# Second and third adjacency sweeps re-cut: five raw slots, a shorter high-part ring and turned-tile ring, and a new piece order around the sweep boundary with its stop flags and loads

A Trainium2 kernel in raw Bass, reviewed for correctness before it was run.

## The reference

~~~python
import numpy as np
import jax
import jax.numpy as jnp
def _softmax(x, axis=-1):
    return jax.nn.softmax(x, axis=axis)
def _gelu(x):
    return jax.nn.gelu(x, approximate=True)
def _silu(x):
    return jax.nn.silu(x)
def _sigmoid(x):
    return jax.nn.sigmoid(x)
def _layernorm(x, axis=-1, eps=1e-05):
    m = jnp.mean(x, axis=axis, keepdims=True)
    v = jnp.var(x, axis=axis, keepdims=True)
    return (x - m) / jnp.sqrt(v + eps)
def _scatter_add(tgt, idx, src, axis=0):
    return tgt.at[idx].add(src)
def _segment_sum(src, seg, n):
    return jax.ops.segment_sum(src, seg, n)
kernel_name = 'mk_adj_preln_d2_adj_r2_643c5d'
def setup_inputs(seed: int=0):
    np.random.seed(seed)
    _w = jnp.asarray
    def _rec_inputs():
        import jax
        import jax.numpy as jnp
        _gk = jax.random.key(seed)
        x = -0.000929 + 1 * jax.random.normal(jax.random.fold_in(_gk, 1), (4096, 128), jnp.float32)
        _w = (1.0 + jnp.arange(4096, dtype=jnp.float32)) ** (-0.5)
        _w = _w / _w.mean()
        _pij = jnp.clip(0.00195312 * _w[:, None] * _w[None, :], 0.0, 1.0)
        _a = jax.random.uniform(jax.random.fold_in(_gk, 2), (4096, 4096)) < _pij
        _a = jnp.logical_or(_a, jnp.eye(4096, dtype=bool))
        _af = _a.astype(jnp.float32)
        _af = _af * jax.random.uniform(jax.random.fold_in(_gk, 3), (4096, 4096), jnp.float32, 0.05, 1)
        adj = _af
        return (x, adj)
    x, adj = _rec_inputs()
    def _L0_gnn_setup():
        import jax, jax.numpy as jnp
        import numpy as np
        N, E, D = (4096, 4096, 128)
        key = jax.random.key(seed)
        k1, k2 = jax.random.split(key)
        X = jax.random.normal(k1, (N, D), dtype=jnp.float32)
        H = jax.random.uniform(k2, (N, E), dtype=jnp.float32)
        return {'X': X, 'H': H}
    _L0_gnn_all = _L0_gnn_setup()
    _L0_gnn_in = {k: v for k, v in _L0_gnn_all.items() if k in ()}
    del _L0_gnn_all
    def _L1_gnn_setup():
        import jax, jax.numpy as jnp
        import numpy as np
        N = 8192
        U = 128
        AVG_DEGREE = 32
        key = jax.random.key(seed)
        kx, ka, kw = jax.random.split(key, 3)
        x = jax.random.normal(kx, (N, U), dtype=jnp.float32)
        adj = (jax.random.uniform(ka, (N, N)) < AVG_DEGREE / N).astype(jnp.float32)
        W = jax.random.normal(kw, (U, U), dtype=jnp.float32) * 0.05
        b = jnp.zeros((U,), dtype=jnp.float32)
        return {'x': x, 'adj': adj, 'W': W, 'b': b}
    _L1_gnn_all = _L1_gnn_setup()
    _L1_gnn_in = {k: v for k, v in _L1_gnn_all.items() if k in ('W', 'b')}
    del _L1_gnn_all
    return {'x': x, 'adj': adj, 'L1_gnn_W': _L1_gnn_in['W'], 'L1_gnn_b': _L1_gnn_in['b']}
def reference(x, adj, L1_gnn_W, L1_gnn_b):
    import jax
    import jax.numpy as jnp
    def _L0_gnn_ref(X, H):
        import jax, jax.numpy as jnp
        import numpy as np
        N, E, D = (4096, 4096, 128)
        msg = jnp.matmul(H.T, X)
        inv_deg = 1.0 / H.sum(axis=0)
        inv_deg = jnp.where(jnp.isinf(inv_deg), 0.0, inv_deg)
        return msg * inv_deg[:, None]
    def _L1_gnn_ref(x, adj, W, b):
        import jax, jax.numpy as jnp
        import numpy as np
        N = 8192
        U = 128
        AVG_DEGREE = 32
        adj = jax.lax.stop_gradient(adj)
        neigh1 = adj @ x
        x1 = jax.nn.swish(neigh1 @ W + b)
        neigh2 = adj @ x1
        x2 = jax.nn.swish(neigh2 @ W + b)
        return x2
    h = jnp.maximum(_layernorm(x, axis=-1), 0.0)
    x = x + _L0_gnn_ref(h, adj)
    h = jnp.maximum(_layernorm(x, axis=-1), 0.0)
    x = x + _L1_gnn_ref(h, adj, L1_gnn_W, L1_gnn_b)
    return x
_drawn_inputs = setup_inputs
def setup_inputs(seed=0):
    import zlib
    import numpy as np
    out = dict(_drawn_inputs(seed))
    spreads = {'L1_gnn_b': (0.0, 0.1)}
    factors = {}
    for name, (base, spread) in spreads.items():
        noise = np.random.default_rng([zlib.crc32(name.encode()), seed]).standard_normal(out[name].shape)
        drawn = base * np.exp(spread * noise) if base else spread * noise
        out[name] = jnp.asarray(drawn.astype(out[name].dtype))
    for name, factor in factors.items():
        out[name] = (out[name] * factor).astype(out[name].dtype)
    return out
~~~

## The kernel before

This version passed the check below.

~~~python
import concourse.bass as bass
from concourse import mybir
from contextlib import ExitStack
P = 128
N = 4096
NT = N // P
EPS = 1e-5
FLT_MAX = 3.4028234663852886e38
QUARTERS = 4
QC = N // QUARTERS
PAIRS = NT // 2
RAW1 = 5
RISE = 14
RING1 = 5
HEAD = ((0, 2), (2, 4), (4, 8), (8, 16), (16, 24), (24, 32))
HEAD_PAIRS = (0, 0, 1, 3, 5, 7)
WHOLE1 = (0, 1, 4, 7, 10, 13, 15)
WHOLE1_LAST = (0, 1, 4, 7, 10, 12, 13, 14, 15)
WHOLE1_FIRST = (0, 1, 2, 3, 4, 5, 7, 8, 10, 13, 15)
LATE_ROWS = (2, 3, 5, 8)
SPLIT_ROWS = (6, 9, 11, 12, 14) + LATE_ROWS
SB = 32
BC = QC // (P // SB)
GROUP = 512
GB = GROUP // SB
GROUPS = N // GROUP
UC = 2
QU = 4
QT = QU * UC
WHOLE3 = (0, 5, 10, 15)
DVE_EVEN, DVE_ODD = (3, 13), (3, 8, 13)
DVE_LAG = 3
SPLIT3 = tuple(j for j in range(QUARTERS * QU) if j not in WHOLE3)
RAW3 = 4
TURN = 9
TURN_OFF = 4
REST_LAG = 2
RING3 = 6
RING_OFF = 2
ORDER = (0, 1, 2, 3, 4, 5, 6, 7, 7, 6, 0, 1, 2, 3, 4, 5)
FIRST = ((0, 0), (0, 1), (0, 2), (1, 0), (1, 1), (1, 2), (0, 3), (1, 3))
PIECES = FIRST + tuple((n, q) for n in range(2, 2 * GROUPS) for q in range(QUARTERS))
SWEEP2 = GROUPS * QUARTERS
UNITS3 = QU * len(PIECES)
EARLY3 = (60, 61, 62, 63)
AHEAD3 = (1, 2)
PIECE0_AT = (44, 46, 50, 53)
PIECE0_ORDER = (0, 2, 1, 3)
COPY_FROM = 6
KEPT = range(SWEEP2, SWEEP2 + RAW3)
SP_BLOCKS, ACT_BLOCKS = (0, 1), (2, 3)
STORE_ORDER = (0, 2, 1, 3)
def build(nc, x_in, adj, w_in, b_in, out):
    f32, f32r = mybir.dt.float32, mybir.dt.float32r
    ALU, ACT = mybir.AluOpType, mybir.ActivationFunctionType
    x_tiles = x_in.rearrange("(t p) d -> p t d", p=P)
    adj_tiles = adj.rearrange("(t p) c -> p t c", p=P)
    adj_blocks = adj.rearrange("(t p) c -> p t c", p=SB)
    nodes = "(q b m c) d -> q b c m d"
    out_nodes = out.rearrange(nodes, q=QUARTERS, b=P // SB, m=QT, c=SB)
    ctx = ExitStack()
    with ctx:
        def sb(name, shape, dt=f32, into=ctx):
            return into.enter_context(nc.sbuf_tensor(name, shape, dt))
        def ps(name, shape):
            return ctx.enter_context(nc.psum_tensor(name, shape, f32))
        def sem(name):
            return ctx.enter_context(nc.semaphore(name))
        x = sb("x", [P, NT, P])
        ident = sb("ident", [P, P])
        ones = sb("ones", [P, 2])
        consts = sb("consts", [P, 3])
        f2_hi = sb("f2_hi", [P, UC * len(SPLIT3), P], f32r)
        f2_lo = sb("f2_lo", [P, UC * len(SPLIT3), P], f32r)
        f2_w = sb("f2_w", [P, UC * len(WHOLE3), P])
        stats = sb("stats", [P, 16, 6])
        mv = sb("mv", [P, NT, 2])
        norm = sb("norm", [P, 4, NT])
        deg, inv_deg = sb("deg", [P, QT]), sb("inv_deg", [P, QT])
        sweep1, sweep2, whole_tiles = ExitStack(), ExitStack(), ExitStack()
        u = sb("u", [P, QT - UC, P], into=sweep1)
        degs = sb("degs", [P, QC], into=sweep1)
        msgT = sb("msgT", [P, QC], into=sweep1)
        h = sb("h", [P, NT, P], into=sweep1)
        room = sb("room", [P, 256], into=sweep1)
        raw1 = sb("raw1", [P, RAW1, 2, QC], into=sweep1)
        h_hi = sb("h_hi", [P, 2 * len(SPLIT_ROWS), P], f32r, into=sweep1)
        h_lo = sb("h_lo", [P, 2 * len(SPLIT_ROWS), P], f32r, into=sweep1)
        a_hi = sb("a_hi", [P, RING1, QC], f32r, into=sweep1)
        a_lo = sb("a_lo", [P, RING1, QC], f32r, into=sweep1)
        early = sb("early", [P, TURN - TURN_OFF, UC, GROUP], into=sweep1)
        x_rows = sb("x_rows", [P, NT, P], into=sweep1)
        sweep1.close()
        f3_hi = sb("f3_hi", [P, UC * len(SPLIT3), P], f32r, into=sweep2)
        f3_lo = sb("f3_lo", [P, UC * len(SPLIT3), P], f32r, into=sweep2)
        f3_w = sb("f3_w", [P, UC * len(WHOLE3), P], into=sweep2)
        raw3 = {3: sb("raw3_3", [P, GB, BC], into=sweep2)}
        nT = sb("nT", [P, QC], into=sweep2)
        zs = sb("zs", [P, QT, P], into=sweep2)
        w = sb("w", [P, P], into=sweep2)
        bias = sb("bias", [P, P], into=sweep2)
        at_hi = sb("at_hi", [P, RING3, UC, GROUP], f32r, into=sweep2)
        for n in (1, 2):
            raw3[n] = sb(f"raw3_{n}", [P, GB, BC], into=sweep2)
        spare = sb("spare", [P, 256], into=sweep2)
        turned = sb("turned", [P, TURN, UC, GROUP], into=whole_tiles)
        whole_tiles.close()
        at_lo = sb("at_lo", [P, TURN, UC, GROUP], f32r, into=sweep2)
        raw3[0] = sb("raw3_0", [P, GB, BC], into=sweep2)
        sweep2.close()
        m_ps = ps("m_ps", [P, QC])
        dg = ps("dg", [P, 2, QC])
        tp = ps("tp", [P, 2, 512])
        x_loaded = [sem(f"x_loaded{b}") for b in range(len(HEAD))]
        nodes_copied = sem("nodes_copied")
        w_loaded, b_loaded = sem("w_loaded"), sem("b_loaded")
        consts_set, consts_ready = sem("consts_set"), sem("consts_ready")
        raw1_loaded = [sem(f"raw1_loaded{n}") for n in range(RAW1)]
        mv_ready = sem("mv_ready")
        norm_ready = sem("norm_ready")
        h_ready = sem("h_ready")
        h_lo_ready = sem("h_lo_ready")
        late_rounded = sem("late_rounded")
        hi1_done, lo1_done = sem("hi1_done"), sem("lo1_done")
        deg_added = sem("deg_added")
        degs_half, degs_ready = sem("degs_half"), sem("degs_ready")
        main1_done, rest1_done = sem("main1_done"), sem("rest1_done")
        half_done = sem("half_done")
        msgT_copied = sem("msgT_copied")
        msg_turned = sem("msg_turned")
        inv_ready = sem("inv_ready")
        u_ready = sem("u_ready")
        relu_done = sem("relu_done")
        h2_ready = sem("h2_ready")
        dve_step, act_step, pool_step = sem("dve_step"), sem("act_step"), sem("pool_step")
        raw3_loaded = [sem(f"raw3_loaded{n}") for n in range(RAW3)]
        t3_done = sem("t3_done")
        hi3_done = sem("hi3_done")
        lo3_pool, lo3_dve = sem("lo3_pool"), sem("lo3_dve")
        main3_done, rest3_done = sem("main3_done"), sem("rest3_done")
        n_copied = sem("n_copied")
        xw_done = sem("xw_done")
        z_ready = sem("z_ready")
        x1_split, x1_ready = sem("x1_split"), sem("x1_ready")
        silu_done = sem("silu_done")
        y_ready = sem("y_ready")
        y_out = sem("y_out")
        block = ctx.enter_context(nc.Block())
        def whole1(v):
            return v % PAIRS in {0: WHOLE1_FIRST, QUARTERS - 1: WHOLE1_LAST}.get(v // PAIRS, WHOLE1)
        splits1 = [v for v in range(QUARTERS * PAIRS) if not whole1(v)]
        def split1(v):
            return splits1.index(v)
        def split_before(v):
            return sum(s < v for s in splits1)
        def whole3(unit):
            return PIECES[unit // QU][1] * QU + unit % QU in WHOLE3
        splits3 = [unit for unit in range(UNITS3) if not whole3(unit)]
        def split3(unit):
            return splits3.index(unit)
        def by_dve(unit):
            n, q = PIECES[unit // QU]
            return q * QU + unit % QU in (DVE_ODD if n % 2 else DVE_EVEN)
        def wait_lo3(eng, unit):
            mine = [s for s in splits3 if by_dve(s) == by_dve(unit)]
            eng.wait_ge(lo3_dve if by_dve(unit) else lo3_pool, mine.index(unit) + 1)
        def lo3(eng, unit):
            s = split3(unit)
            eng.wait_ge(hi3_done, s + 1)
            return eng.tensor_tensor(at_lo[:, place(unit)], turned_tile(unit), at_hi[:, ring3(s)].bitcast(f32),
                                     ALU.subtract)
        def place(unit):
            return (unit + TURN_OFF) % TURN
        def ring3(s):
            return (s + RING_OFF) % RING3
        def turned_tile(unit):
            if by_dve(unit):
                return dg[:, 1, :].rearrange("p (m r) -> p m r", m=UC)
            return turned[:, place(unit)]
        def last_unit(n):
            return max(QU * i + QU - 1 for i in range(len(PIECES)) if PIECES[i][0] == n)
        def first_unit(n):
            return min(QU * i for i in range(len(PIECES)) if PIECES[i][0] == n)
        def piece_loads(i):
            return i // RAW3 + (1 if i < SWEEP2 else 0)
        def pair_of(n):
            return n // 2
        def group_after(unit, later, hurried):
            ends = [n for n in range(2 * GROUPS) if last_unit(n) == unit - (hurried if n == GROUPS - 1 else later)]
            return ends[0] if ends else None
        def compact(tiles, kind):
            return UC * kind.index(tiles // UC) + tiles % UC
        def split_tiles(q):
            return sum(UC for j in SPLIT3 if j < q * QU)
        def turned_free(eng, unit):
            back = unit - TURN
            if back >= 0:
                if whole3(back):
                    eng.wait_ge(main3_done, back + 1)
                else:
                    eng.wait_ge(rest3_done, split3(back) + 1)
            elif place(unit) < TURN_OFF:
                eng.wait_ge(rest1_done, len(splits1))
            if by_dve(unit):
                earlier = [s for s in splits3 if by_dve(s) and s < unit]
                if earlier:
                    wait_lo3(eng, earlier[-1])
                else:
                    eng.wait_ge(degs_ready, QUARTERS)
        def raw3_free(eng, i):
            if i == 0:
                eng.wait_ge(h_ready, NT)
                eng.wait_ge(nodes_copied, QUARTERS * (P // SB))
            elif i in (1, 2):
                eng.wait_ge(main1_done, splits1[-1] + 1)
                eng.wait_ge(lo1_done, 2 * len(splits1))
                eng.wait_ge(rest1_done, len(splits1))
            elif i == 3:
                eng.wait_ge(main1_done, QUARTERS * PAIRS - 2)
                eng.wait_ge(deg_added, QUARTERS * PAIRS - 2)
            elif i >= RAW3:
                eng.wait_ge(t3_done, QU * (i - RAW3 + 1))
        def load3(eng, i, blocks):
            n, q = PIECES[i]
            rows = slice(ORDER[n] * GB, (ORDER[n] + 1) * GB)
            raw3_free(eng, i)
            for b in blocks:
                eng.dma_start(raw3[i % RAW3][b * SB:(b + 1) * SB],
                              adj_blocks[:, rows, q * QC + b * BC:q * QC + (b + 1) * BC])\
                   .then_inc(raw3_loaded[i % RAW3], 16)
        def parts(r):
            return (0, 1) if r == GROUPS - 1 else (0,)
        def tiles(r, part):
            n = QT // len(parts(r))
            return slice(part * n, (part + 1) * n)
        def m_tiles(r, part):
            return m_ps[:, :].rearrange("p (t d) -> p t d", d=P)[:, tiles(r, part)]
        def store(eng, r, part, blocks):
            q, m = ORDER[2 * r] // 2, tiles(r, part)
            eng.wait_ge(y_ready, r - QUARTERS + part + 1)
            for b in blocks:
                eng.dma_start(out_nodes[q, b][:, m], x[b * SB:(b + 1) * SB, q * QT:(q + 1) * QT][:, m])\
                   .then_inc(y_out, 16)
        def head_parts(v):
            return [b for b in range(len(HEAD)) if HEAD_PAIRS[b] == v]
        def turned_nodes(dst, half=None):
            blocks = slice(0, P // SB) if half is None else slice(2 * half, 2 * half + 2)
            return dst.rearrange("p (m b c) -> p b m c", b=P // SB, c=SB)[:, blocks]
        def natural(src):
            return src.rearrange("p (b m c) -> p b m c", m=QT, c=SB)
        @block.sync
        def _(sp):
            def load1(v):
                q, k = v // PAIRS, v % PAIRS
                if v >= RAW1:
                    back = v - RAW1
                    sp.wait_ge(deg_added, back + 1)
                    if whole1(back):
                        sp.wait_ge(main1_done, back + 1)
                    else:
                        sp.wait_ge(lo1_done, 2 * split1(back) + 2)
                sp.dma_start(raw1[:, v % RAW1], adj_tiles[:, 2 * k:2 * k + 2, q * QC:(q + 1) * QC])\
                  .then_inc(raw1_loaded[v % RAW1], 16)
            for v in range(QUARTERS * PAIRS):
                for b in head_parts(v):
                    lo, hi = HEAD[b]
                    sp.dma_start(x_rows[:, lo:hi], x_tiles[:, lo:hi]).then_inc(x_loaded[b], 16)
                load1(v)
            for i in range(1, len(PIECES)):
                if i not in KEPT:
                    load3(sp, i, SP_BLOCKS)
            for r in range(QUARTERS, GROUPS - 1):
                store(sp, r, 0, STORE_ORDER)
            for part in parts(GROUPS - 1):
                store(sp, GROUPS - 1, part, SP_BLOCKS)
            sp.wait_ge(y_out, 16 * (P // SB) * sum(len(parts(n)) for n in range(QUARTERS, GROUPS)))
        @block.tensor
        def _(pe):
            def main1(v, half):
                q, k = v // PAIRS, v % PAIRS
                cols = slice(half * 512, (half + 1) * 512)
                acc = m_ps[:, cols]
                if half == 0:
                    pe.wait_ge(raw1_loaded[v % RAW1], 16 * (v // RAW1 + 1))
                    if whole1(v):
                        pe.wait_ge(h_ready, 2 * k + 2)
                    else:
                        pe.wait_ge(h_lo_ready, SPLIT_ROWS.index(k) + 1)
                if k == 0 and q > 0:
                    pe.wait_ge(msgT_copied, 2 * (q - 1) + half + 1)
                for i in range(2):
                    first = k == 0 and i == 0
                    if whole1(v):
                        last = k == PAIRS - 1 and i == 1 and whole1(v - 1)
                        mm = pe.matmul(acc, h[:, 2 * k + i], raw1[:, v % RAW1, i, cols], start=first, stop=last)
                    else:
                        r, s = 2 * SPLIT_ROWS.index(k) + i, 2 * split1(v) + i
                        if half == 0:
                            pe.wait_ge(hi1_done, s + 1)
                        pe.matmul(acc, h_hi[:, r], a_hi[:, s % RING1, cols], start=first, stop=False)
                        mm = pe.matmul(acc, h_lo[:, r], a_hi[:, s % RING1, cols], start=False, stop=False)
                if half == 1:
                    mm.then_inc(main1_done, 1)
                elif k == PAIRS - 1 and whole1(v - 1):
                    mm.then_inc(half_done, 1)
            def rest1(v, half):
                k = v % PAIRS
                cols = slice(half * 512, (half + 1) * 512)
                for i in range(2):
                    r, s = 2 * SPLIT_ROWS.index(k) + i, 2 * split1(v) + i
                    if half == 0:
                        pe.wait_ge(lo1_done, s + 1)
                    mm = pe.matmul(m_ps[:, cols], h_hi[:, r], a_lo[:, s % RING1, cols], start=False,
                                   stop=k == PAIRS - 2 and i == 1)
                if half == 0 and k == PAIRS - 2:
                    mm.then_inc(half_done, 1)
                if half == 1:
                    mm.then_inc(rest1_done, 1)
            def pair1(v):
                before = v % PAIRS > 0 and not whole1(v - 1)
                if v % PAIRS == PAIRS - 1:
                    for half in range(2):
                        main1(v, half)
                        if before:
                            rest1(v - 1, half)
                else:
                    main1(v, 0)
                    main1(v, 1)
                    if before:
                        rest1(v - 1, 0)
                        rest1(v - 1, 1)
            def turn_message(q, part):
                if part == 0:
                    pe.wait_ge(degs_ready, q + 1)
                    pe.wait_ge(u_ready, 2 * q)
                    for m in range(QT):
                        mm = pe.matmul(tp[:, 1, m:m + 1], degs[:, m * P:(m + 1) * P],
                                       ones[:, 0:1], start=True, stop=True)
                    mm.then_inc(msg_turned, 1)
                    pe.wait_ge(msgT_copied, 2 * q + 2)
                else:
                    pe.wait_ge(inv_ready, q + 1)
                for m in range(QT // 2):
                    t = part * (QT // 2) + m
                    mm = pe.transpose(tp[:, part, m * P:(m + 1) * P], msgT[:, t * P:(t + 1) * P], ident[:, :])
                mm.then_inc(msg_turned, 1)
            def main3(unit):
                n, q = PIECES[unit // QU]
                j = q * QU + unit % QU
                f_hi, f_lo, f_w = (f2_hi, f2_lo, f2_w) if n < GROUPS else (f3_hi, f3_lo, f3_w)
                acc = dg[:, 0, (n % 2) * 512:(n % 2 + 1) * 512]
                first = unit == first_unit(n)
                if first and n < 2:
                    pe.wait_ge(degs_half, QUARTERS)
                elif first:
                    pe.wait_ge(n_copied, n - 1)
                if n == 0 and unit % QU == 0:
                    pe.wait_ge(h2_ready, q + 1)
                if n == GROUPS and unit % QU == 0:
                    pe.wait_ge(x1_ready, q + 1)
                if whole3(unit):
                    pe.wait_ge(t3_done, unit + 1)
                    for c in range(UC):
                        mm = pe.matmul(acc, f_w[:, UC * WHOLE3.index(j) + c], turned[:, place(unit), c],
                                       start=first and c == 0, stop=False)
                else:
                    s, r = ring3(split3(unit)), UC * SPLIT3.index(j)
                    pe.wait_ge(hi3_done, split3(unit) + 1)
                    for c in range(UC):
                        pe.matmul(acc, f_hi[:, r + c], at_hi[:, s, c], start=first and c == 0, stop=False)
                        mm = pe.matmul(acc, f_lo[:, r + c], at_hi[:, s, c], start=False, stop=False)
                mm.then_inc(main3_done, 1)
            def rest3(unit):
                n, q = PIECES[unit // QU]
                r = UC * SPLIT3.index(q * QU + unit % QU)
                f_hi = f2_hi if n < GROUPS else f3_hi
                wait_lo3(pe, unit)
                for c in range(UC):
                    mm = pe.matmul(dg[:, 0, (n % 2) * 512:(n % 2 + 1) * 512], f_hi[:, r + c], at_lo[:, place(unit), c],
                                   start=False, stop=unit + 1 == last_unit(n) and c == UC - 1)
                mm.then_inc(rest3_done, 1)
            def xw(r):
                pe.wait_ge(n_copied, 2 * r + 2)
                pe.wait_ge(z_ready, r)
                if r > QUARTERS:
                    pe.wait_ge(y_ready, r - QUARTERS)
                if r == 0:
                    pe.wait_ge(w_loaded, 16)
                for part in parts(r):
                    for m in range(QT)[tiles(r, part)]:
                        mm = pe.matmul(m_ps[:, m * P:(m + 1) * P], nT[:, m * P:(m + 1) * P], w[:, :],
                                       start=True, stop=True)
                    mm.then_inc(xw_done, 1)
            pe.wait_ge(consts_ready, 1)
            for _ in range(RISE):
                pe.matmul(tp[:, 0, 0:P], ident[:, :], ident[:, :], start=True, stop=True)
            for v in range(QUARTERS * PAIRS):
                pair1(v)
                if v >= PAIRS and v % PAIRS == 2:
                    turn_message(v // PAIRS - 1, 0)
                if v >= PAIRS and v % PAIRS == (8 if v // PAIRS == QUARTERS - 1 else 9):
                    turn_message(v // PAIRS - 1, 1)
            for unit in range(UNITS3):
                main3(unit)
                if unit >= REST_LAG and not whole3(unit - REST_LAG):
                    rest3(unit - REST_LAG)
                if unit == 1:
                    turn_message(QUARTERS - 1, 0)
                if unit == 7:
                    turn_message(QUARTERS - 1, 1)
                ended = group_after(unit, 6, 4)
                if ended is not None and ended % 2 == 1:
                    xw(pair_of(ended))
            for unit in range(UNITS3 - REST_LAG, UNITS3):
                if not whole3(unit):
                    rest3(unit)
            xw(GROUPS - 1)
        @block.scalar
        def _(act):
            def relu(dst, src, t):
                return act.activation(dst, src, ACT.Relu, bias=norm[:, 3, t:t + 1], scale=norm[:, 2, t:t + 1])
            def norm_rows(k):
                for b in range(len(HEAD)):
                    if HEAD[b][0] == 2 * k:
                        act.wait_ge(norm_ready, b + 1)
                for t in (2 * k, 2 * k + 1):
                    if k in splits1:
                        relu(h_hi[:, 2 * SPLIT_ROWS.index(k) + t % 2], x_rows[:, t], t)
                    relu(h[:, t], x_rows[:, t], t).then_inc(h_ready, 1)
            def copy_nodes(q, b):
                rows = slice(q * QT + 2 * b, q * QT + 2 * b + 2)
                for i in range(P // SB):
                    nodes = slice(q * QT + i, (q + 1) * QT, P // SB)
                    ins = act.activation(x[b * SB:(b + 1) * SB, nodes], x_rows[i * SB:(i + 1) * SB, rows], ACT.Copy)
                ins.then_inc(nodes_copied, 1)
            def round_late(k):
                r = 2 * SPLIT_ROWS.index(k)
                act.wait_ge(h_ready, 2 * k + 2)
                act.activation(h_hi[:, r:r + 2], h[:, 2 * k:2 * k + 2], ACT.Copy).then_inc(late_rounded, 1)
            def hi1(v):
                act.wait_ge(raw1_loaded[v % RAW1], 16 * (v // RAW1 + 1))
                for i in range(2):
                    s = 2 * split1(v) + i
                    if s >= RING1:
                        act.wait_ge(main1_done, splits1[(s - RING1) // 2] + 1)
                        act.wait_ge(lo1_done, s - RING1 + 1)
                    act.activation(a_hi[:, s % RING1], raw1[:, v % RAW1, i], ACT.Copy).then_inc(hi1_done, 1)
            def copy_message(q):
                act.wait_ge(msg_turned, 3 * q)
                act.wait_ge(half_done, q + 1)
                act.activation(turned_nodes(msgT[:, :], 0), natural(m_ps[:, 0:512]), ACT.Copy).then_inc(msgT_copied, 1)
                act.wait_ge(main1_done, (q + 1) * PAIRS)
                act.wait_ge(rest1_done, split_before((q + 1) * PAIRS))
                act.activation(turned_nodes(msgT[:, :], 1), natural(m_ps[:, 512:1024]), ACT.Copy).then_inc(msgT_copied, 1)
            def relu2(q, part):
                act.wait_ge(norm_ready, len(HEAD) + q + 1)
                act.wait_ge(h2_ready, q)
                units = [q * QU + part * QU // 2 + n for n in range(QU // 2)]
                split = [j for j in units if j in SPLIT3]
                for j in units:
                    for t in range(UC * j, UC * j + UC):
                        if j in split:
                            ins = relu(u[:, compact(t, SPLIT3) - split_tiles(q)], x[:, t], t)
                        else:
                            relu(f2_w[:, compact(t, WHOLE3)], x[:, t], t)
                    if j == split[-1]:
                        ins.then_inc(act_step, 1)
                act.wait_ge(act_step, 2 * q + part + 1)
                lo, hi = UC * SPLIT3.index(split[0]), UC * SPLIT3.index(split[-1]) + UC
                act.activation(f2_hi[:, lo:hi], u[:, lo - split_tiles(q):hi - split_tiles(q)], ACT.Copy)\
                   .then_inc(relu_done, 1)
            def hi3(unit):
                s = split3(unit)
                act.wait_ge(t3_done, unit + 1)
                if s == 0:
                    act.wait_ge(main1_done, splits1[-1] + 1)
                    act.wait_ge(rest1_done, len(splits1))
                    act.wait_ge(deg_added, splits1[-1] + 1)
                if s == RING3 - RING_OFF:
                    act.wait_ge(main1_done, QUARTERS * PAIRS)
                    act.wait_ge(deg_added, QUARTERS * PAIRS)
                if s >= RING3:
                    act.wait_ge(main3_done, splits3[s - RING3] + 1)
                    wait_lo3(act, splits3[s - RING3])
                act.activation(at_hi[:, ring3(s)], turned_tile(unit), ACT.Copy).then_inc(hi3_done, 1)
            def copy_n(n):
                r = pair_of(n)
                act.wait_ge(main3_done, last_unit(n) + 1)
                act.wait_ge(rest3_done, split3(last_unit(n) - 1) + 1)
                act.wait_ge(xw_done, r) if r >= 1 else None
                half = ORDER[n] % 2
                act.activation(turned_nodes(nT[:, :], half),
                               natural(dg[:, 0, (n % 2) * 512:(n % 2 + 1) * 512]), ACT.Copy).then_inc(n_copied, 1)
            def silu(r, part=0):
                z = zs[:, tiles(r, part)]
                act.wait_ge(z_ready, r + part + 1)
                dst = z if r < QUARTERS else m_tiles(r, part)
                act.activation(dst, z, ACT.Silu).then_inc(silu_done, 1)
            def x1_hi(r):
                act.wait_ge(silu_done, r + 1)
                for mm in range(QU):
                    j, tiles = r * QU + mm, slice(UC * mm, UC * mm + UC)
                    dst = f3_w if j in WHOLE3 else f3_hi
                    at = UC * (WHOLE3 if j in WHOLE3 else SPLIT3).index(j)
                    ins = act.activation(dst[:, at:at + UC], zs[:, tiles], ACT.Copy)
                ins.then_inc(x1_split, 1)
            normed = 0
            for v in splits1:
                while normed < PAIRS and normed < v + 2:
                    norm_rows(normed)
                    normed += 1
                if v == splits1[split_before(PAIRS)]:
                    for late in LATE_ROWS:
                        round_late(late)
                if v >= PAIRS and v == splits1[split_before(v // PAIRS * PAIRS)]:
                    copy_message(v // PAIRS - 1)
                hi1(v)
                nth = split1(v) - split_before(v // PAIRS * PAIRS)
                if v >= 2 * PAIRS and nth < 2:
                    relu2(v // PAIRS - 2, nth)
                if 0 <= split1(v) - COPY_FROM < QUARTERS * (P // SB):
                    copy_nodes(*divmod(split1(v) - COPY_FROM, P // SB))
                if v in PIECE0_AT:
                    load3(act, 0, (PIECE0_ORDER[PIECE0_AT.index(v)],))
            load3(act, 1, ACT_BLOCKS)
            load3(act, 2, ACT_BLOCKS)
            relu2(QUARTERS - 2, 0)
            relu2(QUARTERS - 2, 1)
            for unit in AHEAD3:
                hi3(unit)
            copy_message(QUARTERS - 1)
            for unit in range(UNITS3):
                if not whole3(unit) and unit not in AHEAD3:
                    hi3(unit)
                i = unit // QU + RAW3 - 1
                if unit in (1, 3):
                    load3(act, 3, ACT_BLOCKS[unit // 2:unit // 2 + 1])
                if unit % QU in (0, 2) and RAW3 <= i < len(PIECES) and i not in KEPT:
                    load3(act, i, ACT_BLOCKS[unit % QU // 2:unit % QU // 2 + 1])
                if unit == 7:
                    act.dma_start(w[:, :], w_in).then_inc(w_loaded, 16)
                    act.dma_start(bias[:, :], b_in.rearrange("(a d) -> a d", a=1).to_broadcast([P, P]))\
                       .then_inc(b_loaded, 16)
                if unit in (18, 21):
                    relu2(QUARTERS - 1, (18, 21).index(unit))
                ended = group_after(unit, 6, 4)
                if ended is not None:
                    copy_n(ended)
                ended = group_after(unit, 13, 9)
                if ended is not None and ended % 2 == 1:
                    silu(pair_of(ended))
                    if ended < GROUPS:
                        x1_hi(pair_of(ended))
            copy_n(2 * GROUPS - 1)
            for part in parts(GROUPS - 1):
                silu(GROUPS - 1, part)
            for part in parts(GROUPS - 1):
                store(act, GROUPS - 1, part, ACT_BLOCKS)
        @block.vector
        def _(dve):
            count = [0]
            def step(ins):
                count[0] += 1
                ins.then_inc(dve_step, 1)
                dve.wait_ge(dve_step, count[0])
            def statistics(src, tiles, ready):
                dve.wait_ge(mv_ready, ready)
                for n, t in enumerate(tiles):
                    ins = dve.bn_stats(stats[:, n, :], src[:, t])
                step(ins)
                for n, t in enumerate(tiles):
                    ins = dve.bn_aggr(mv[:, t, :], stats[:, n, :])
                return ins
            def head(b):
                dve.wait_ge(x_loaded[b], 16)
                statistics(x_rows, range(*HEAD[b]), b).then_inc(mv_ready, 1)
            def add_degrees(v):
                src = raw1[:, v % RAW1]
                dve.wait_ge(raw1_loaded[v % RAW1], 16 * (v // RAW1 + 1))
                if v % PAIRS == 0:
                    if v > 0:
                        dve.wait_ge(degs_ready, v // PAIRS)
                    dve.tensor_copy(dg[:, :, :], src).then_inc(deg_added, 1)
                else:
                    dve.wait_ge(deg_added, v)
                    dve.tensor_tensor(dg[:, :, :], src, dg[:, :, :], ALU.add).then_inc(deg_added, 1)
            def sum_degrees(q):
                dve.wait_ge(deg_added, (q + 1) * PAIRS)
                dve.wait_ge(msg_turned, 3 * q)
                total = turned_nodes(degs[:, :])
                dve.tensor_copy(total, natural(dg[:, 0, :])).then_inc(degs_half, 1)
                dve.wait_ge(degs_half, q + 1)
                dve.tensor_tensor(total, natural(dg[:, 1, :]), total, ALU.add).then_inc(degs_ready, 1)
            def invert(q):
                total, inv, finite = (tp[:, 1, n * QT:(n + 1) * QT] for n in range(3))
                clamped = deg[:, :]
                dve.wait_ge(msg_turned, 3 * q + 1)
                step(dve.reciprocal(inv, total))
                step(dve.tensor_scalar(clamped, inv, -FLT_MAX, FLT_MAX, ALU.max, ALU.min))
                step(dve.tensor_tensor(finite, inv, clamped, ALU.is_equal))
                dve.tensor_tensor(inv_deg[:, :], clamped, finite, ALU.mult).then_inc(inv_ready, 1)
            def add_message(q, part):
                dve.wait_ge(msg_turned, 3 * q + 2 + part)
                dve.wait_ge(inv_ready, q + 1)
                if part == 0:
                    dve.wait_ge(nodes_copied, (q + 1) * (P // SB))
                for m in range(QT // 2):
                    k = part * (QT // 2) + m
                    row = x[:, q * QT + k, :]
                    ins = dve.scalar_tensor_tensor(out=row, in0=tp[:, part, m * P:(m + 1) * P],
                                                   scalar=inv_deg[:, k:k + 1], in1=row, op0=ALU.mult, op1=ALU.add)
                ins.then_inc(u_ready, 1)
            def node_statistics(q, part):
                dve.wait_ge(u_ready, 2 * q + part + 1)
                k = q * QT + part * (QT // 2)
                ins = statistics(x, range(k, k + QT // 2), len(HEAD) + q)
                if part == 1:
                    ins.then_inc(mv_ready, 1)
            def turn3(unit):
                i, m = unit // QU, unit % QU * UC
                if unit % QU == 0:
                    dve.wait_ge(raw3_loaded[i % RAW3], 16 * (P // SB) * piece_loads(i))
                turned_free(dve, unit)
                src = raw3[i % RAW3][:, :, m * SB:(m + UC) * SB].rearrange("p t (m c) -> p m t c", c=SB)
                dst = turned_tile(unit).rearrange("p m (t r) -> p m t r", r=SB)
                dve.transpose(dst, src).then_inc(t3_done, 1)
            def add_bias(r, part=0):
                m = tiles(r, part)
                dve.wait_ge(xw_done, r + part + 1)
                if r == 0:
                    dve.wait_ge(b_loaded, 16)
                if 1 <= r <= QUARTERS:
                    dve.wait_ge(x1_ready, r)
                elif r > QUARTERS:
                    dve.wait_ge(silu_done, r)
                dve.tensor_tensor(zs[:, m], m_tiles(r, part),
                                  bias[:, :].rearrange("p (a d) -> p a d", a=1)
                                  .to_broadcast([P, QT // len(parts(r)), P]), ALU.add).then_inc(z_ready, 1)
            def residual(r, part=0):
                q, m = ORDER[2 * r] // 2, tiles(r, part)
                dve.wait_ge(silu_done, r + part + 1)
                rows = x[:, q * QT:(q + 1) * QT][:, m]
                dve.tensor_tensor(rows, m_tiles(r, part), rows, ALU.add)\
                   .then_inc(y_ready, 1)
            for b in head_parts(0):
                head(b)
            for v in range(QUARTERS * PAIRS):
                add_degrees(v)
                for b in head_parts(v + 1):
                    head(b)
                q, k = v // PAIRS - 1, v % PAIRS
                if q >= 0:
                    at = (6, 7, 8, 10, 11) if q == QUARTERS - 2 else (7, 8, 9, 12, 13)
                    if k == at[0]:
                        invert(q)
                    if k == at[1]:
                        add_message(q, 0)
                    if k == at[2]:
                        node_statistics(q, 0)
                    if k == at[3]:
                        add_message(q, 1)
                    if k == at[4]:
                        node_statistics(q, 1)
                if k == PAIRS - 1:
                    sum_degrees(q + 1)
                if v in EARLY3:
                    turn3(EARLY3.index(v))
            last = QUARTERS - 1
            for unit in range(len(EARLY3), UNITS3):
                turn3(unit)
                if unit == 7:
                    invert(last)
                if unit == 8:
                    add_message(last, 0)
                if unit == 9:
                    node_statistics(last, 0)
                if unit == 12:
                    add_message(last, 1)
                if unit == 13:
                    node_statistics(last, 1)
                if by_dve(unit - DVE_LAG):
                    lo3(dve, unit - DVE_LAG).then_inc(lo3_dve, 1)
                ended = group_after(unit, 13, 9)
                if ended is not None and ended % 2 == 1:
                    add_bias(pair_of(ended))
                ended = group_after(unit, 18, 14)
                if ended is not None and ended % 2 == 1 and ended >= GROUPS:
                    residual(pair_of(ended))
            for unit in range(UNITS3 - DVE_LAG, UNITS3):
                if by_dve(unit):
                    lo3(dve, unit).then_inc(lo3_dve, 1)
            for part in parts(GROUPS - 1):
                add_bias(GROUPS - 1, part)
            for part in parts(GROUPS - 1):
                residual(GROUPS - 1, part)
        @block.gpsimd
        def _(pool):
            for n, value in enumerate((EPS, -1.0, -0.5)):
                pool.memset(consts[:, n:n + 1], value)
            pool.memset(ones[:, :], 1.0)
            pool.memset(ident[:, :], 0.0).then_inc(consts_set, 1)
            pool.wait_ge(consts_set, 1)
            pool.affine_select(out=ident[:, :], in_=ident[:, :], compare_op=ALU.not_equal, fill=1.0,
                               base=0, pattern=[[-1, P]], channel_multiplier=1).then_inc(consts_ready, 1)
            def scale_shift(lo, hi, n):
                eps, minus, power = (consts[:, m:m + 1].to_broadcast([P, hi - lo]) for m in range(3))
                pool.wait_ge(mv_ready, n + 1)
                pool.tensor_tensor(norm[:, 0, lo:hi], mv[:, lo:hi, 1], eps, ALU.add)
                pool.tensor_tensor(norm[:, 1, lo:hi], mv[:, lo:hi, 0], minus, ALU.mult).then_inc(pool_step, 1)
                pool.wait_ge(pool_step, 2 * n + 1)
                pool.tensor_tensor(norm[:, 2, lo:hi], norm[:, 0, lo:hi], power, ALU.pow).then_inc(pool_step, 1)
                pool.wait_ge(pool_step, 2 * n + 2)
                pool.tensor_tensor(norm[:, 3, lo:hi], norm[:, 1, lo:hi], norm[:, 2, lo:hi], ALU.mult)\
                    .then_inc(norm_ready, 1)
            def lo_h(k):
                r = 2 * SPLIT_ROWS.index(k)
                pool.wait_ge(h_ready, 2 * k + 2)
                if k in LATE_ROWS:
                    pool.wait_ge(late_rounded, LATE_ROWS.index(k) + 1)
                pool.tensor_tensor(h_lo[:, r:r + 2], h[:, 2 * k:2 * k + 2], h_hi[:, r:r + 2].bitcast(f32),
                                   ALU.subtract).then_inc(h_lo_ready, 1)
            def lo1(v):
                for i in range(2):
                    s = 2 * split1(v) + i
                    pool.wait_ge(hi1_done, s + 1)
                    if s >= RING1:
                        pool.wait_ge(rest1_done, (s - RING1) // 2 + 1)
                    pool.tensor_tensor(a_lo[:, s % RING1], raw1[:, v % RAW1, i], a_hi[:, s % RING1].bitcast(f32),
                                       ALU.subtract).then_inc(lo1_done, 1)
            def lo_h2(q):
                tiles = slice(split_tiles(q), split_tiles(q + 1))
                pool.wait_ge(relu_done, 2 * q + 2)
                pool.tensor_tensor(f2_lo[:, tiles], u[:, 0:split_tiles(q + 1) - split_tiles(q)],
                                   f2_hi[:, tiles].bitcast(f32), ALU.subtract).then_inc(h2_ready, 1)
            def lo_x1(r):
                pool.wait_ge(x1_split, r + 1)
                split = [mm for mm in range(QU) if r * QU + mm in SPLIT3]
                for mm in split:
                    at = UC * SPLIT3.index(r * QU + mm)
                    ins = pool.tensor_tensor(f3_lo[:, at:at + UC], zs[:, UC * mm:UC * mm + UC],
                                             f3_hi[:, at:at + UC].bitcast(f32), ALU.subtract)
                ins.then_inc(x1_ready, 1)
            for b, (lo, hi) in enumerate(HEAD[:-1]):
                scale_shift(lo, hi, b)
            for v in splits1:
                q, k = v // PAIRS, v % PAIRS
                if q == 0:
                    lo_h(k)
                if v == splits1[split_before(PAIRS)]:
                    for late in LATE_ROWS:
                        lo_h(late)
                lo1(v)
                if v == splits1[0]:
                    scale_shift(*HEAD[-1], len(HEAD) - 1)
                if q >= 1 and k == 14:
                    scale_shift((q - 1) * QT, q * QT, len(HEAD) + q - 1)
                if q >= 2 and k == 5:
                    lo_h2(q - 2)
            scale_shift((QUARTERS - 2) * QT, (QUARTERS - 1) * QT, len(HEAD) + QUARTERS - 2)
            for unit in AHEAD3:
                lo3(pool, unit).then_inc(lo3_pool, 1)
            lo_h2(QUARTERS - 2)
            for unit in range(UNITS3):
                if not whole3(unit) and not by_dve(unit) and unit not in AHEAD3:
                    lo3(pool, unit).then_inc(lo3_pool, 1)
                if unit == 15:
                    scale_shift((QUARTERS - 1) * QT, NT, len(HEAD) + QUARTERS - 1)
                if unit == 21:
                    lo_h2(QUARTERS - 1)
                ended = group_after(unit, 14, 10)
                if ended is not None and ended % 2 == 1 and ended < GROUPS:
                    lo_x1(pair_of(ended))
_INS = ["x", "adj", "L1_gnn_W", "L1_gnn_b"]
def kernel(**inputs):
    import numpy as _np
    import concourse.bacc as _bacc
    from concourse import mybir as _mybir
    from concourse.bass_utils import run_bass_kernel_spmd as _run
    nc = _bacc.Bacc("TRN2", target_bir_lowering=False, num_devices=1)
    arrays, args = {}, []
    for name in _INS:
        a = _np.ascontiguousarray(inputs[name])
        arrays[f"in_{name}_dram"] = a
        args.append(nc.dram_tensor(f"in_{name}_dram", a.shape, _mybir.dt.from_np(a.dtype), kind="ExternalInput").ap())
    args.append(nc.dram_tensor("out_dram", (N, P), _mybir.dt.float32, kind="ExternalOutput").ap())
    build(nc, *args)
    r = _run(nc, [arrays], core_ids=[0])
    return r.results[0]["out_dram"]
~~~

## The change

The change spends SBUF on a fifth raw adjacency slot in place of the longer `at_hi` and `turned` rings, so loads can run further ahead. Groups 6 and 7 are interleaved at the end of one sweep and groups 8 and 9 at the start of the next. The last five pieces of sweep two are then exactly the first five pieces of sweep three and need no reload. Stop flags and the PSUM evacuation wait now come from `last_split` and `closing`, because a group's last unit is no longer always a whole tile.

~~~diff
--- before.py
+++ after.py
@@ -30,17 +30,19 @@
 WHOLE3 = (0, 5, 10, 15)
 DVE_EVEN, DVE_ODD = (3, 13), (3, 8, 13)
 DVE_LAG = 3
 SPLIT3 = tuple(j for j in range(QUARTERS * QU) if j not in WHOLE3)
-RAW3 = 4
-TURN = 9
-TURN_OFF = 4
+RAW3 = 5
+TURN = 8
+TURN_OFF = 3
 REST_LAG = 2
-RING3 = 6
-RING_OFF = 2
+RING3 = 3
 ORDER = (0, 1, 2, 3, 4, 5, 6, 7, 7, 6, 0, 1, 2, 3, 4, 5)
 FIRST = ((0, 0), (0, 1), (0, 2), (1, 0), (1, 1), (1, 2), (0, 3), (1, 3))
-PIECES = FIRST + tuple((n, q) for n in range(2, 2 * GROUPS) for q in range(QUARTERS))
+TAIL2 = ((6, 3), (7, 3), (6, 2), (7, 0), (6, 0), (7, 1), (6, 1), (7, 2))
+HEAD3 = tuple((n, q) for q in range(QUARTERS) for n in (GROUPS, GROUPS + 1))
+PIECES = (FIRST + tuple((n, q) for n in range(2, GROUPS - 2) for q in range(QUARTERS)) + TAIL2 + HEAD3
+          + tuple((n, q) for n in range(GROUPS + 2, 2 * GROUPS) for q in range(QUARTERS)))
 SWEEP2 = GROUPS * QUARTERS
 UNITS3 = QU * len(PIECES)
 EARLY3 = (60, 61, 62, 63)
 AHEAD3 = (1, 2)
@@ -93,17 +95,17 @@
         sweep1.close()
         f3_hi = sb("f3_hi", [P, UC * len(SPLIT3), P], f32r, into=sweep2)
         f3_lo = sb("f3_lo", [P, UC * len(SPLIT3), P], f32r, into=sweep2)
         f3_w = sb("f3_w", [P, UC * len(WHOLE3), P], into=sweep2)
-        raw3 = {3: sb("raw3_3", [P, GB, BC], into=sweep2)}
+        raw3 = {n: sb(f"raw3_{n}", [P, GB, BC], into=sweep2) for n in (3, 4)}
+        zs = sb("zs", [P, QT, P], into=sweep2)
         nT = sb("nT", [P, QC], into=sweep2)
-        zs = sb("zs", [P, QT, P], into=sweep2)
         w = sb("w", [P, P], into=sweep2)
         bias = sb("bias", [P, P], into=sweep2)
+        spare = sb("spare", [P, 256], into=sweep2)
         at_hi = sb("at_hi", [P, RING3, UC, GROUP], f32r, into=sweep2)
         for n in (1, 2):
             raw3[n] = sb(f"raw3_{n}", [P, GB, BC], into=sweep2)
-        spare = sb("spare", [P, 256], into=sweep2)
         turned = sb("turned", [P, TURN, UC, GROUP], into=whole_tiles)
         whole_tiles.close()
         at_lo = sb("at_lo", [P, TURN, UC, GROUP], f32r, into=sweep2)
         raw3[0] = sb("raw3_0", [P, GB, BC], into=sweep2)
@@ -166,22 +168,26 @@
             eng.wait_ge(lo3_dve if by_dve(unit) else lo3_pool, mine.index(unit) + 1)
         def lo3(eng, unit):
             s = split3(unit)
             eng.wait_ge(hi3_done, s + 1)
-            return eng.tensor_tensor(at_lo[:, place(unit)], turned_tile(unit), at_hi[:, ring3(s)].bitcast(f32),
+            return eng.tensor_tensor(at_lo[:, place(unit)], turned_tile(unit), at_hi[:, s % RING3].bitcast(f32),
                                      ALU.subtract)
         def place(unit):
             return (unit + TURN_OFF) % TURN
-        def ring3(s):
-            return (s + RING_OFF) % RING3
         def turned_tile(unit):
             if by_dve(unit):
                 return dg[:, 1, :].rearrange("p (m r) -> p m r", m=UC)
             return turned[:, place(unit)]
         def last_unit(n):
             return max(QU * i + QU - 1 for i in range(len(PIECES)) if PIECES[i][0] == n)
         def first_unit(n):
             return min(QU * i for i in range(len(PIECES)) if PIECES[i][0] == n)
+        def last_split(n):
+            return max(unit for unit in splits3 if PIECES[unit // QU][0] == n)
+        def closing(n):
+            if last_split(n) + REST_LAG >= last_unit(n):
+                return last_split(n), True
+            return last_unit(n), False
         def piece_loads(i):
             return i // RAW3 + (1 if i < SWEEP2 else 0)
         def pair_of(n):
             return n // 2
@@ -217,8 +223,11 @@
                 eng.wait_ge(rest1_done, len(splits1))
             elif i == 3:
                 eng.wait_ge(main1_done, QUARTERS * PAIRS - 2)
                 eng.wait_ge(deg_added, QUARTERS * PAIRS - 2)
+            elif i == 4:
+                eng.wait_ge(main1_done, QUARTERS * PAIRS)
+                eng.wait_ge(deg_added, QUARTERS * PAIRS)
             elif i >= RAW3:
                 eng.wait_ge(t3_done, QU * (i - RAW3 + 1))
         def load3(eng, i, blocks):
             n, q = PIECES[i]
@@ -361,11 +370,11 @@
                 if whole3(unit):
                     pe.wait_ge(t3_done, unit + 1)
                     for c in range(UC):
                         mm = pe.matmul(acc, f_w[:, UC * WHOLE3.index(j) + c], turned[:, place(unit), c],
-                                       start=first and c == 0, stop=False)
+                                       start=first and c == 0, stop=closing(n) == (unit, False) and c == UC - 1)
                 else:
-                    s, r = ring3(split3(unit)), UC * SPLIT3.index(j)
+                    s, r = split3(unit) % RING3, UC * SPLIT3.index(j)
                     pe.wait_ge(hi3_done, split3(unit) + 1)
                     for c in range(UC):
                         pe.matmul(acc, f_hi[:, r + c], at_hi[:, s, c], start=first and c == 0, stop=False)
                         mm = pe.matmul(acc, f_lo[:, r + c], at_hi[:, s, c], start=False, stop=False)
@@ -376,9 +385,9 @@
                 f_hi = f2_hi if n < GROUPS else f3_hi
                 wait_lo3(pe, unit)
                 for c in range(UC):
                     mm = pe.matmul(dg[:, 0, (n % 2) * 512:(n % 2 + 1) * 512], f_hi[:, r + c], at_lo[:, place(unit), c],
-                                   start=False, stop=unit + 1 == last_unit(n) and c == UC - 1)
+                                   start=False, stop=closing(n) == (unit, True) and c == UC - 1)
                 mm.then_inc(rest3_done, 1)
             def xw(r):
                 pe.wait_ge(n_copied, 2 * r + 2)
                 pe.wait_ge(z_ready, r)
@@ -475,19 +484,16 @@
                 if s == 0:
                     act.wait_ge(main1_done, splits1[-1] + 1)
                     act.wait_ge(rest1_done, len(splits1))
                     act.wait_ge(deg_added, splits1[-1] + 1)
-                if s == RING3 - RING_OFF:
-                    act.wait_ge(main1_done, QUARTERS * PAIRS)
-                    act.wait_ge(deg_added, QUARTERS * PAIRS)
                 if s >= RING3:
                     act.wait_ge(main3_done, splits3[s - RING3] + 1)
                     wait_lo3(act, splits3[s - RING3])
-                act.activation(at_hi[:, ring3(s)], turned_tile(unit), ACT.Copy).then_inc(hi3_done, 1)
+                act.activation(at_hi[:, s % RING3], turned_tile(unit), ACT.Copy).then_inc(hi3_done, 1)
             def copy_n(n):
                 r = pair_of(n)
                 act.wait_ge(main3_done, last_unit(n) + 1)
-                act.wait_ge(rest3_done, split3(last_unit(n) - 1) + 1)
+                act.wait_ge(rest3_done, split3(last_split(n)) + 1)
                 act.wait_ge(xw_done, r) if r >= 1 else None
                 half = ORDER[n] % 2
                 act.activation(turned_nodes(nT[:, :], half),
                                natural(dg[:, 0, (n % 2) * 512:(n % 2 + 1) * 512]), ACT.Copy).then_inc(n_copied, 1)
@@ -532,10 +538,10 @@
             for unit in range(UNITS3):
                 if not whole3(unit) and unit not in AHEAD3:
                     hi3(unit)
                 i = unit // QU + RAW3 - 1
-                if unit in (1, 3):
-                    load3(act, 3, ACT_BLOCKS[unit // 2:unit // 2 + 1])
+                if unit in (1, 2, 3, 5):
+                    load3(act, 3 + unit // 3, ACT_BLOCKS[(1, 2, 3, 5).index(unit) % 2:][:1])
                 if unit % QU in (0, 2) and RAW3 <= i < len(PIECES) and i not in KEPT:
                     load3(act, i, ACT_BLOCKS[unit % QU // 2:unit % QU // 2 + 1])
                 if unit == 7:
                     act.dma_start(w[:, :], w_in).then_inc(w_loaded, 16)
~~~

## The check

The check is the build for the chip, then a run in the instruction-level simulator with its race detector on. The run must end, and the outputs must be finite and agree with the reference within bounds. The ways it can end:

A. it passes
B. a data race: two accesses to the same memory (SBUF, PSUM or DRAM) that nothing orders, a PSUM bank conflict among them
C. a semaphore race: a wait that different increments can meet, or an increment or clear that is not ordered with a wait and can change what the wait sees
D. deadlock or hang: instructions wait on each other for ever, whether the build finds the cycle, the simulator stops, or the run times out
E. NaN or inf turns up in an output or on the way
F. wrong values: finite, but they differ from the reference by more than the check allows
G. a read of memory that was never written or still holds another tile's data, or an access out of bounds
H. the build refuses the kernel: no space, an operand or instruction that the hardware rules do not allow, or a check of the builder such as low-precision accumulation
I. the chip stops the program with an error

## The review, before the run

**SBUF overlay.** Byte offsets are per partition from the sweep base.
- `raw3_3` is 28672–45056, which is raw1 slots 0 and 1. `raw3_4` is 45056–61440, slots 2 and 3. `zs` and `nT` fill slot 4.
- `w`, `bias`, `spare` and `at_hi` cover 69632–83968, inside `h_hi` and `h_lo`.
- `raw3_1` and `raw3_2` reach 116736, exactly two `a_lo` slots in. `turned` covers the other three `a_lo` slots plus `early`, which matches `TURN_OFF = 3`. The total is still 165888.

**First use of the overlaid bytes.**
- Slots 2 and 3 last hold v=62 and v=63, both whole. The new `i == 4` branch waits for 64 on `main1_done` and on `deg_added`. Safe.
- `at_hi` lies over `h_hi`/`h_lo`. The `s == 0` waits (60, 30, 60) cover it, so dropping the second wait is sound.
- Units 5, 6 and 7 take places 0–2 and wait for `rest1_done`. Safe.

**Raw slots.** Pieces 27–31 are (7,0), (6,0), (7,1), (6,1), (7,2). Pieces 32–36 are (8,0), (9,0), (8,1), (9,1), (8,2), with `ORDER[8] = 7` and `ORDER[9] = 6`. Data and slots (i % 5) match. `piece_loads` gives 6, 6, 6, 7, 7 for the kept pieces and 7 for piece 37, as loaded. ACT issues blocks 2 and 3 of piece 3 at units 1 and 2, and of piece 4 at units 3 and 5. Each block is loaded once.

**Rings.** `hi3` waits for `main3_done` and for the low part of the split three back. A DVE low part comes at most three units later, after a `turn3` that needs nothing newer. DVE units stay at least four apart, so `dg[:, 1]` is free in time. No cycle here.

**PSUM.** Groups 6 and 7, and 8 and 9, use different banks. `n_copied >= n - 1` guards each restart. `closing` puts the stop on the last `rest3`, and `copy_n` waits for that split. At the boundary, `main3(128)` waits for `copy_n(6)` at ACT unit 129, which needs only PE work through unit 127. Safe.

**Least trusted: `group_after`, unchanged, under the new order.** It collects every n that satisfies the test and does `return ends[0] if ends else None`. Group 7 uses the hurried offset and all others the later one.
- Previously `last_unit(6)` was 111 and `last_unit(7)` was 127.
- Now group 6 ends with piece 30, so `last_unit(6) = 123`. Group 7 ends with piece 31, so `last_unit(7) = 127`.
- For `group_after(unit, 13, 9)`, 123 + 13 = 136 and 127 + 9 = 136. At unit 136 `ends` is [6, 7] and the call returns 6.
- The callers test `ended % 2 == 1`. DVE therefore never emits `add_bias(3)`, and ACT never emits `silu(3)` or `x1_hi(3)`.
- For Pool's `group_after(unit, 14, 10)`, both give 137, so `lo_x1(3)` is dropped too.
- The 6/4 calls give 129 and 131, so both copies and `xw(3)` survive. The 18/14 collision at 141 is harmless, since `residual` needs `ended >= GROUPS`.

**Consequence.** `x1_ready` is incremented only by `lo_x1`, and only r = 0, 1, 2 remain, at Pool units 45, 77 and 109. Its final value is 3. PE executes `pe.wait_ge(x1_ready, q + 1)` for n = 8. That passes at units 128, 136 and 144, but at unit 152, piece (8,3), it waits for 4. No other increment exists.

PE stops there. `main3_done` and `rest3_done` freeze, then `hi3` starves on its three-slot ring and `turn3` on `turned_free`. Pool starves for `hi3_done`, and SP for `t3_done`. The wait also keeps PE from reading the unwritten quarter of `f3_*`, so wrong values or NaN do not come first. Nothing before unit 152 showed an unordered access.

Chances: A 3%, B 2%, C 1%, D 91%, E 0.5%, F 1%, G 1%, H 0.5%, I 0%.

Forecast: D

## The result

The version deadlocked.

~~~text
DeadlockException: Deadlock detected!
simulate(): machine quiescent with 18 timeline(s) still parked — deadlock:
  core 0 I-2371: parked on SemWait { wait: SyncWait { sync_type: semaphore, id: 153, ant_name: Some("x1_ready"), wait_mode: sem_ge_imm, wait_value: Some(4), wait_reg: None }, receive_overhead_ns: 12 }
  core 0 I-361: parked on SemWait { wait: SyncWait { sync_type: semaphore, id: 143, ant_name: Some("t3_done"), wait_mode: sem_ge_imm, wait_value: Some(160), wait_reg: None }, receive_overhead_ns: 0 }
  core 0 I-4221: parked on SemWait { wait: SyncWait { sync_type: semaphore, id: 147, ant_name: Some("main3_done"), wait_mode: sem_ge_imm, wait_value: Some(153), wait_reg: None }, receive_overhead_ns: 4 }
  core 0 I-5554: parked on SemWait { wait: SyncWait { sync_type: semaphore, id: 148, ant_name: Some("rest3_done"), wait_mode: sem_ge_imm, wait_value: Some(114), wait_reg: None }, receive_overhead_ns: 7 }
  core 0 I-5556: parked on DeviceAcquire { device: Engine { engine: DVE, component: WAIT_STAGE }, role: OTHER, parts: DeviceParts { mask: 65535, mode: 0 } }
  core 0 I-6328: parked on SemWait { wait: SyncWait { sync_type: semaphore, id: 144, ant_name: Some("hi3_done"), wait_mode: sem_ge_imm, wait_value: Some(118), wait_reg: None }, receive_overhead_ns: 35 }
  core 0 I-6330: parked on DeviceAcquire { device: Engine { engine: Pool, component: WAIT_STAGE }, role: OTHER, parts: DeviceParts { mask: 65535, mode: 0 } }
  core 0 I-6332: parked on DeviceAcquire { device: Engine { engine: Pool, component: WAIT_STAGE }, role: OTHER, parts: DeviceParts { mask: 65535, mode: 0 } }
  core 0 I-6334: parked on DeviceAcquire { device: Engine { engine: Pool, component: WAIT_STAGE }, role: OTHER, parts: DeviceParts { mask: 65535, mode: 0 } }
  core 0 I-6336: parked on DeviceAcquire { device: Engine { engine: Pool, component: WAIT_STAGE }, role: OTHER, parts: DeviceParts { mask: 65535, mode: 0 } }
  core 0 I-6338: parked on DeviceAcquire { device: Engine { engine: Pool, component: WAIT_STAGE }, role: OTHER, parts: DeviceParts { mask: 65535, mode: 0 } }
  core 0 I-6340: parked on DeviceAcquire { device: Engine { engine: Pool, component: WAIT_STAGE }, role: OTHER, parts: DeviceParts { mask: 65535, mode: 0 } }
  core 0 I-6342: parked on DeviceAcquire { device: Engine { engine: Pool, component: WAIT_STAGE }, role: OTHER, parts: DeviceParts { mask: 65535, mode: 0 } }
  core 0 I-6344: parked on DeviceAcquire { device: Engine { engine: Pool, component: WAIT_STAGE }, role: OTHER, parts: DeviceParts { mask: 65535, mode: 0 } }
[cut]
~~~

## The repair

A later version passed the same check. Against the failing version:

~~~diff
--- before.py
+++ after.py
@@ -192,7 +192,7 @@
         def pair_of(n):
             return n // 2
         def group_after(unit, later, hurried):
-            ends = [n for n in range(2 * GROUPS) if last_unit(n) == unit - (hurried if n == GROUPS - 1 else later)]
+            ends = [n for n in range(2 * GROUPS) if last_unit(n) == unit - (hurried if n in (GROUPS - 2, GROUPS - 1) else later)]
             return ends[0] if ends else None
         def compact(tiles, kind):
             return UC * kind.index(tiles // UC) + tiles % UC
~~~

## Why

**Lines.** The cause sits in an unchanged helper, `group_after`, whose list is reduced by `return ends[0] if ends else None`. It drops no match only if no two groups satisfy the test at the same unit. Its offset is `hurried if n == GROUPS - 1 else later`, so group 7 uses the short offset and every other group the long one. The change reorders `PIECES` with `TAIL2`, and that brings two groups together.

**Arithmetic.** Before the change groups 6 and 7 ended at units 111 and 127. In the new list (6,1) is piece 30 and (7,2) is piece 31, so `last_unit(6)` is 123 and `last_unit(7)` is 127. The ends are now 4 units apart, and the 13/9, 14/10 and 18/14 calls each give group 7 an offset 4 smaller.

- `group_after(unit, 13, 9)`: 123 + 13 = 127 + 9 = 136. It returns 6. The callers require `ended % 2 == 1`, so DVE never emits `add_bias(3)` and ACT never emits `silu(3)` or `x1_hi(3)`.
- `group_after(unit, 14, 10)`: both give 137, so Pool never emits `lo_x1(3)`.
- The 6/4 calls give 129 and 131, so both `copy_n` calls and `xw(3)` remain.
- The 18/14 calls meet at 141, but `residual` needs `ended >= GROUPS`, so nothing is lost.

**Order of events.** `x1_ready` is incremented only in `lo_x1`, emitted at Pool units 45, 77 and 109. Its final value is 3. PE's `pe.wait_ge(x1_ready, q + 1)` for n = 8 asks for 1, 2, 3 and 4 at units 128, 136, 144 and 152. The last is the printed `x1_ready` wait for 4.

No holder exists. The dropped calls belonged at DVE and ACT unit 136 and Pool unit 137, and the other printed waits show all three engines already past those units:

- `main3_done` stops at 152. ACT wants 153 in `hi3(156)`, because split 114 is unit 152 and split 117 is unit 156.
- `hi3_done` stops at 117. Pool wants 118, for `lo3` of unit 156.
- `rest3_done` stops at 113. DVE wants 114 in `turn3(159)`: 159 − 8 = 151, which is split 113.
- `t3_done` stops at 159. SP wants 160, to reload the slot for piece 44.

These four engines wait, directly or through one another, for PE. PE waits for an instruction that was never emitted, so this is a missing producer and not a cycle.

**Repair.** The one changed line gives group 6 the hurried offset too: `n in (GROUPS - 2, GROUPS - 1)`. The matches become 132 and 136, 133 and 137, 137 and 141, and 127 and 131. No other group meets them. At 136 the call returns 7, the three dropped calls return on DVE and ACT, and at 137 `lo_x1(3)` supplies the fourth increment.

This restores the missing work, so it cures the fault for this piece order. It does not harden the helper: `ends[0]` still discards a second match silently. `copy_n(6)` also moves from ACT unit 129 to 127, which the cure did not need.

**Not settled.** The log is cut, so the remaining parked timelines are not seen. The instruction numbers are tied to units only through the wait values. Since the repaired version passes with only this line changed, the rest of the change satisfies the check. Returning every match from `group_after` would also remove the drop (not run).

## On a chip

Yes, the kernel would hang: the increment is absent from the program, so no timing on silicon can bring `x1_ready` to 4. This rests on the code and on the Trainium skill's "Debugging Trainium Hangs", which lists unsatisfiable semaphore waits as a cause of hangs and describes the execute timeout that ends them; no chip run is shown.

## The review in hindsight

The review was right in letter, cause and place. The deciding step was to recompute `last_unit` for the new `PIECES` and put 123 and 127 into an unchanged helper: "At unit 136 `ends` is [6, 7] and the call returns 6." It then counted `x1_ready` to 3 against a wait for 4 at unit 152, which is the wait the tool printed.

Its account of how the other engines stop also agrees with the log: `hi3` on its ring, `turn3` on `turned_free`, Pool on `hi3_done` and SP on `t3_done`. The parts it called safe (overlay, slots, loads, stop flags) are borne out by the repaired version, which passes with those lines unchanged. No real flaw shows.

## What to carry to other kernels

When a work order is rearranged, recompute every helper that schedules by position in that order, including helpers the diff does not touch. A lookup that collects several matches and returns the first depends on the matches being unique: put the new positions and every offset pair into it and look for equal sums. Where engine programs are emitted by such lookups, a collision can remove instructions silently, so count the emitted increments of each semaphore against its largest wait.
